# A change to a kernel

A Trainium2 kernel in raw Bass for eight cores. Each change is traced through the code before it is run; then its result is given, and at the end why.

## The inputs

The reference program's inputs, by name, type and shape, before any split over the cores:

~~~text
L0_attn_a_x: float32 [8, 2048, 1024]
L0_attn_a_Wq: float32 [1024, 1024]
L0_attn_a_Wk: float32 [1024, 1024]
L0_attn_a_Wv: float32 [1024, 1024]
L0_attn_b_norm1_w: float32 [1024]
L0_attn_b_Wq: float32 [1024, 1024]
L0_attn_b_Wk: float32 [1024, 1024]
L0_attn_b_Wv: float32 [1024, 1024]
L0_attn_b_beta_w: float32 [1024, 1]
L0_attn_b_beta_b: float32 [1]
L0_attn_b_Wo: float32 [1024, 1024]
L0_attn_b_alpha_logit: float32 [1024]
L0_attn_b_norm2_w: float32 [1024]
L0_attn_b_w_gate: float32 [1024, 2048]
L0_attn_b_w_up: float32 [1024, 2048]
L0_attn_b_w_down: float32 [2048, 1024]
L0_ffn_w_router: float32 [1024]
L0_ffn_W1: float32 [1024, 4096]
L0_ffn_b1: float32 [4096]
L0_ffn_W2: float32 [4096, 1024]
L0_ffn_b2: float32 [1024]
~~~

## The kernel

This version passes the check below. Parts that the changes do not touch are left out, as marked.

~~~python
import numpy as np
import ml_dtypes
from contextlib import ExitStack
import concourse.bass as bass
import concourse.mybir as mybir
from concourse.bass_utils import run_bass_kernel_spmd
F32 = mybir.dt.float32
BF16 = mybir.dt.bfloat16
I32 = mybir.dt.int32
AF = mybir.ActivationFunctionType
ALU = mybir.AluOpType
AX = mybir.AxisListType.X
BF = ml_dtypes.bfloat16
P = 128
B = 8
T = 2048
D = 1024
HID = 2048
FF = 4096
GAMMA = 0.96875
C2 = 256
# ... lines 22 to 28 stand in the diff
NSLOT = 8
NPE = 7
def build_consts():
    c = {}
    c['ident16'] = np.eye(P, dtype=np.float32).astype(BF)
    c['ident32'] = np.eye(P, dtype=np.float32)
    c['ones32'] = np.ones((P, P), dtype=np.float32)
    jj = np.arange(P)[:, None]
    ii = np.arange(P)[None, :]
    c['mask_jle'] = (jj <= ii).astype(np.float32).astype(BF)
    c['mask_gt'] = (jj > ii).astype(np.float32).astype(BF)
# ... lines 40 to 48 stand in the diff
    mean_scale = [-1.0 if bi in DVE_STATS else -32.0 for bi in range(B)]
    c['mean_scale'] = np.tile(np.array(mean_scale, dtype=np.float32), (P, 1))
    return c
SIGNALS = [
# ... lines 53 to 126 left out
    [('v0_score', 1), ('v1_score', 1)],
    [('v0_sdiag', 4), ('v1_sdiag', 4)],
# ... lines 129 to 147 stand in the diff
    [('v0_h1mm', 64), ('v1_h1mm', 64)],
    [('v0_gelu', 64), ('v1_gelu', 64)],
# ... lines 150 to 161 left out
    [('zrow', 16)],
    [('v0_ldw1', 64), ('v1_ldw1', 64)],
# ... lines 164 to 170 stand in the diff
    def __init__(self, nc, es):
        self.nc = nc
        self.es = es
    def sb(self, name, shape, dtype):
        return self.es.enter_context(self.nc.sbuf_tensor(name, list(shape), dtype))
    def ps(self, name, shape, dtype=F32):
        return self.es.enter_context(self.nc.psum_tensor(name, list(shape), dtype))
def build_nc():
    consts = build_consts()
    nc = bass.Bass('TRN2', target_bir_lowering=False)
    x_all = nc.dram_tensor('x_all', [B, T, D], F32, kind='ExternalInput').ap()
    wD = {}
    for nm, shape in [('aWq', [D, D]), ('aWk', [D, D]), ('aWv', [D, D]), ('f_router', [1, D]), ('fW1', [D, FF]), ('fb1', [P, FF // P]), ('fW2', [FF, D]), ('fb2', [1, D]), ('b_n1', [P, D // P]), ('bWq', [D, D]), ('bWk', [D, D]), ('bWv', [D, D]), ('b_betaw', [P, D // P]), ('b_betab', [1, 1]), ('bWo', [D, D]), ('b_alpha', [P, D // P]), ('b_n2', [P, D // P]), ('b_gate', [D, HID]), ('b_up', [D, HID]), ('b_down', [HID, D])]:
        wD[nm] = nc.dram_tensor(nm, shape, F32, kind='ExternalInput').ap()
    cD = {}
    for nm, arr in consts.items():
# ... lines 187 to 193 stand in the diff
    es = ExitStack()
    with es:
        b = Mem(nc, es)
        emit(b, consts, cD, wD, x_all, out, sel_dram, upd_dram, y_dram)
    return nc
def emit(b, consts, cD, wD, x_all, out, sel_dram, upd_dram, y_dram):
# ... lines 200 to 208 left out
    def sem(name):
        return handles[name]
    def at(name, count):
        return bases[name] + count
    def total(name):
        return totals[name]
    bc_reg = nc.gpsimd.alloc_register('bc_reg')
    bc2_reg = nc.gpsimd.alloc_register('bc2_reg')
    bcz_reg = nc.gpsimd.alloc_register('bcz_reg')
    x_tok = b.sb('x_tok', (P, NT * D), F32)
    cS = {}
    for nm, arr in consts.items():
        dt = BF16 if arr.dtype == BF else F32
        cS[nm] = b.sb('cs_' + nm, arr.shape, dt)
    st = {nm: b.sb('st_' + nm, (P, NT), F32) for nm in ['rstd', 'nmr', 'rstd1']}
    ag2 = b.sb('st_ag2', (P, 2 * NT), F32)
# ... lines 225 to 231 stand in the diff
    w_sel = b.sb('w_sel', (P, 8), F32)
    fb1_s = b.sb('fb1_s', (P, FF // P), F32)
# ... lines 234 to 246 left out
    m_rec, m_score, m_dot, m_a1, m_a2, m_red, m_nb, m_cum = (coef[:, k * NT:(k + 1) * NT] for k in range(8))
    arena = (nc.sbuf_base + 31) // 32 * 32
    def at_kib(name, shape, dtype, kib):
        return nc.alloc_sbuf_tensor_at(name, list(shape), dtype, offset=arena + int(kib * 1024))
# ... lines 251 to 257 left out
    dot_scrs = [[dot_scr[:, 0:D], dot_scr[:, D:2 * D]], [m_rot[0][:, :], m_rot[1][:, :]]]
    r_bcs = [at_kib('r_bc', (P, D), F32, 120), at_kib('r_bc1', (P, D), F32, 130.25)]
    b2_bcs = [at_kib('b2_bc', (P, D), F32, 124), at_kib('b2_bc1', (P, D), F32, 84)]
    bwk = at_kib('bwk', (P, ND * D), BF16, 100)
    bwv = at_kib('bwv', (P, ND * D), BF16, 116)
    MOD_AT = [dict(xn=0, acc=0, sel_fm=34, w1=50, sel_tok=66, h1q=66, w2=84, sdg=100, cmp=108),
# ... lines 264 to 269 stand in the diff
        pa = [es_ps.enter_context(nc.psum_tensor(f'{name}_a{i}', [P, 512], F32)) for i in range(6)]
        pr = es_ps.enter_context(nc.psum_tensor(f'{name}_r', [P, 1024], F32))
        es_ps.close()
        return pa, pr
    def center_router(v, r_bc):
        v.tensor_reduce(out=m_red[:, 0:1], in_=r_bc[:, :], axis=AX, op=ALU.add)
        v.drain()
        v.tensor_scalar(out=m_red[:, 0:1], in0=m_red[:, 0:1], scalar1=-1.0 / D, scalar2=None, op0=ALU.mult)
        v.drain()
        v.tensor_scalar(out=r_bc[:, :], in0=r_bc[:, :], scalar1=m_red[:, 0:1], scalar2=None, op0=ALU.add)
        v.drain()
    def router_dot_tile(v, inv, tt, i):
        v.scalar_tensor_tensor(out=dot_scrs[inv][i % 2], in0=x_tok[:, tt * D:(tt + 1) * D], scalar=1.0, in1=r_bcs[inv][:, :],
                               op0=ALU.mult, op1=ALU.mult, accum_out=m_dot[:, tt:tt + 1])
        if i % 2 == 1:
            v.drain()
    def emit_attn_a():
# ... lines 287 to 352 left out
        def attn_a_gpsimd(g):
            g.reg_mov(bc_reg, T // 2 - 1)
            g.reg_mov(bc2_reg, T - 1)
            g.reg_mov(bcz_reg, T // 2)
            for nm in consts:
                g.dma_start(out=cS[nm][:, :], in_=cD[nm]).then_inc(sem('ld_c'), 16)
# ... lines 359 to 361 left out
            for gi in range(NGRP):
                g.wait_ge(sem('a_coef'), at('a_coef', gi + 1))
                for j in range(4):
# ... lines 365 to 369 left out
                    g.tensor_scalar(out=diag_of(n), in0=cS['ident32'][:, :], scalar1=coef[:, n:n + 1], scalar2=1.0,
                                    op0=ALU.mult, op1=ALU.mult).then_inc(sem('a_diag'), 1)
# ... lines 372 to 380 left out
            for i in range(NT - 2):
# ... lines 382 to 386 left out
                g.dma_start(out=x_tok[:, tt * D:(tt + 1) * D], in_=x_all[0, tt * P:(tt + 1) * P, :],
                            accum_op=ALU.add).then_inc(sem(f'a_xadd{i % 4}'), 16)
            g.wait_ge(sem('a_xsum'), at('a_xsum', 2))
            g.dma_start(out=mod_buf[0]['w1'][:, :].rearrange('p (k n) -> p k n', k=ND),
                        in_=wD['fW1'].rearrange('(k p) n -> p k n', p=P)[:, :, 0:D]).then_inc(sem('v0_ldw1'), 16)
            g.dma_start(out=mod_buf[0]['w2'][:, :].rearrange('p (k n) -> p k n', k=ND),
# ... lines 393 to 468 left out
        def attn_a_tensor(t):
            t.wait_ge(sem('ld_c'), at('ld_c', total('ld_c')))
            t.wait_ge(sem('a_wvdiag'), at('a_wvdiag', 1))
            for dt in range(ND):
                ii = t.matmul(qps[:, dt * P:(dt + 1) * P], lhsT=cS['ones32'][:, :], rhs=wvd[:, dt * P:(dt + 1) * P],
# ... lines 474 to 489 left out
            def own_transpose(tt):
# ... lines 491 to 493 left out
                for dt in range(ND):
                    ii = t.transpose(out=trq[:, dt * P:(dt + 1) * P], in_=ownln[:, dt * P:(dt + 1) * P],
                                     identity=cS['ident16'][:, :])
# ... lines 497 to 510 left out
            def y_transpose(tt):
# ... lines 512 to 514 left out
                for dt in range(ND):
                    ii = t.transpose(out=try_[:, dt * P:(dt + 1) * P], in_=y16[:, dt * P:(dt + 1) * P],
                                     identity=cS['ident16'][:, :])
# ... lines 518 to 547 left out
        def attn_a_vector(v):
            for dt in (0, 1, 4, 5):
                if dt % 2 == 0:
                    v.wait_ge(sem(f'a_wv{dt // 2}'), at(f'a_wv{dt // 2}', 16))
                ii = v.tensor_reduce(out=wvs_col[:, dt:dt + 1], in_=wv32[:, dt * D:(dt + 1) * D], axis=AX, op=ALU.add)
            ii.then_inc(sem('a_wvsum_v'), 1)
            def tiles(gi):
                for j in range(4):
# ... lines 556 to 561 left out
                    v.scalar_tensor_tensor(out=scr_v[:, j % 2 * D:(j % 2 + 1) * D], in0=x_tile(n), scalar=1.0, in1=wvs_bc[:, :],
                                           op0=ALU.mult, op1=ALU.mult, accum_out=dotw[:, n:n + 1])
# ... lines 564 to 570 left out
            def coefs(gi):
                c0 = 4 * gi
                v.wait_ge(sem('a_stat'), at('a_stat', gi + 1))
                v.tensor_scalar(out=inv4[:, 0:4], in0=mv[:, 2 * c0 + 1:2 * c0 + 8:2], scalar1=1e-05, scalar2=None, op0=ALU.add)
                if gi % 2 == 0:
                    tt = gi // 2
                    v.tensor_scalar(out=nmean[:, tt:tt + 1], in0=mv[:, 2 * c0:2 * c0 + 1], scalar1=-1.0, scalar2=None, op0=ALU.mult)
# ... lines 578 to 580 left out
                v.tensor_tensor(out=coef[:, c0:c0 + 4], in0=dotw[:, c0:c0 + 4], in1=inv8[:, c0:c0 + 4],
                                op=ALU.mult).then_inc(sem('a_coef'), 1)
                v.drain()
            def mean_term(tt):
                c0 = B * tt
                v.tensor_tensor(out=aw8[:, 0:B], in0=coef[:, c0:c0 + B], in1=cS['mean_scale'][:, :], op=ALU.mult)
                v.drain()
                v.scalar_tensor_tensor(out=aw8[:, B:2 * B], in0=mv[:, 2 * c0:2 * c0 + 16:2], scalar=1.0, in1=aw8[:, 0:B],
                                       op0=ALU.mult, op1=ALU.mult, accum_out=nbias[:, tt:tt + 1])
# ... lines 590 to 594 left out
            def y_finish(tt):
# ... lines 596 to 600 left out
                for h in range(2):
                    ii = v.scalar_tensor_tensor(out=y16[:, h * 512:(h + 1) * 512], in0=yps[tt % 2][:, h * 512:(h + 1) * 512],
                                                scalar=nbias[:, tt:tt + 1], in1=z_of(tt)[:, h * 512:(h + 1) * 512], op0=ALU.add, op1=ALU.add)
# ... lines 604 to 609 left out
            v.wait_ge(sem('ld_c'), at('ld_c', total('ld_c')))
            v.drain()
            for dt in range(ND):
                ii = v.tensor_scalar(out=wvd[:, dt * P:(dt + 1) * P], in0=cS['ident32'][:, :], scalar1=wvs_col[:, dt:dt + 1],
                                     scalar2=None, op0=ALU.mult)
            ii.then_inc(sem('a_wvdiag'), 1)
            v.wait_ge(sem('a_wvmm'), at('a_wvmm', 1))
            v.tensor_reduce(out=wvs_mean, in_=qps[:, :], axis=AX, op=ALU.add)
            v.drain()
            v.tensor_scalar(out=wvs_mean, in0=wvs_mean, scalar1=-1.0 / D, scalar2=None, op0=ALU.mult)
            v.drain()
            v.tensor_scalar(out=wvs_bc[:, :], in0=qps[:, :], scalar1=wvs_mean, scalar2=None, op0=ALU.add)
# ... lines 622 to 643 left out
            for c in range(ND):
                sc = s_fm[:, (c % 2) * T:(c % 2 + 1) * T]
                v.wait_ge(sem('a_mmm'), at('a_mmm', c + 1))
                v.tensor_tensor_scan(out=sc[:, 1:T], data0=decay[:, 1:T], data1=mps[c % 2][:, 1:T], initial=0.0,
                                     op0=ALU.mult, op1=ALU.add).then_inc(sem('a_scan'), 1)
# ... lines 649 to 651 left out
                for side in range(2):
                    tt = c + side * (NT // 2)
                    v.tensor_tensor(out=x_tok[:, tt * D:(tt + 1) * D], in0=x_tok[:, tt * D:(tt + 1) * D],
                                    in1=sc[:, side::2], op=ALU.mult).then_inc(sem('a_prod'), 1)
# ... lines 656 to 660 left out
            for side in range(2):
                tt = ND - 1 + side * (NT // 2)
                v.tensor_tensor(out=x_tok[:, tt * D:(tt + 1) * D], in0=x_tok[:, tt * D:(tt + 1) * D],
                                in1=x_last[:, side * D:(side + 1) * D], op=ALU.add).then_inc(sem('a_xsum'), 1)
# ... lines 665 to 672 left out
            v.tensor_scalar(out=ag2[:, 2 * NT - 2:2 * NT - 1], in0=ag2[:, 2 * NT - 2:2 * NT - 1], scalar1=1.0 / 32.0, scalar2=None, op0=ALU.mult)
# ... lines 674 to 700 left out
        for tt in (2 * j, 2 * j + 1):
            v.bn_stats(bn12[:, 12 * tt:12 * tt + 6], x_tok[:, tt * D:tt * D + 512])
            v.bn_stats(bn12[:, 12 * tt + 6:12 * tt + 12], x_tok[:, tt * D + 512:(tt + 1) * D])
    def norm_group_roots(v, g):
        v.drain()
        for tt in range(4 * g, 4 * g + 4):
# ... lines 707 to 709 left out
        v.tensor_scalar(out=ab_v8[:, 8 * g:8 * g + 4], in0=var4, scalar1=1e-05, scalar2=None, op0=ALU.add)
        v.tensor_scalar(out=ab_v8[:, 8 * g + 4:8 * g + 8], in0=var4, scalar1=1.0 + 1e-06, scalar2=1e-11, op0=ALU.mult, op1=ALU.add)
# ... lines 712 to 716 left out
    def norm_scales(v, g):
# ... lines 718 to 720 left out
        v.scalar_tensor_tensor(out=ab_nb[:, 4 * g:4 * g + 4], in0=mean4, scalar=-1.0, in1=ab_sq8[:, 8 * g:8 * g + 4],
                               op0=ALU.mult, op1=ALU.mult)
        v.tensor_copy(asc[:, 4 * g:4 * g + 4], ab_sq8[:, 8 * g + 4:8 * g + 8])
        v.scalar_tensor_tensor(out=bsc[:, 4 * g:4 * g + 4], in0=mean4, scalar=-1.0, in1=ab_sq8[:, 8 * g + 4:8 * g + 8],
                               op0=ALU.mult, op1=ALU.mult).then_inc(sem('ab_asc'), 1)
    def emit_mod(inv):
        V = f'v{inv}_'
        NQ4 = FF // D
        L = mod_buf[inv]
        xn, acc, sel_fm, sel_tok, h1q, w1, w2 = (L[k] for k in ('xn', 'acc', 'sel_fm', 'sel_tok', 'h1q', 'w1', 'w2'))
        sdg, cmp_ = L['sdg'], L['cmp']
        b2_bc = b2_bcs[inv]
# ... lines 733 to 743 stand in the diff
        selps = [es_ps.enter_context(nc.psum_tensor(V + f'selps{i}', [P, D], BF16)) for i in range(2)]
        pos = es_ps.enter_context(nc.psum_tensor(V + 'pos', [P, 512], F32))
        es_ps.close()
        es_ps = ExitStack()
        h1ps = [es_ps.enter_context(nc.psum_tensor(V + f'h1ps{i}', [P, 512], F32)) for i in range(4)]
        h2ps = [es_ps.enter_context(nc.psum_tensor(V + f'h2ps{i}', [P, 512], F32)) for i in range(4)]
# ... lines 750 to 761 stand in the diff
                            in_=wD['fW1'].rearrange('(k p) n -> p k n', p=P)[:, :, q * D:(q + 1) * D]).then_inc(sem(V + 'ldw1'), 16)
                g.wait_ge(sem(V + 'h2mm'), at(V + 'h2mm', 16 * q))
                g.dma_start(out=w2[:, :].rearrange('p (k n) -> p k n', k=ND),
# ... lines 765 to 772 left out
                if inv == 0 and q == 2:
                    g.wait_ge(sem(V + 'h2ev'), at(V + 'h2ev', 16))
# ... lines 775 to 781 stand in the diff
                        g.wait_ge(sem(V + 'xln'), at(V + 'xln', tt + 1))
                    if tt == 8:
                        g.wait_ge(sem(V + 'xln'), at(V + 'xln', NT))
                    g.indirect_dma_start(out=x_tok[:, tt * D:(tt + 1) * D], out_offset=None, in_=upd_dram.ap()[0:1 + P * min(tt + 1, 8), :],
                                         in_offset=bass.IndirectOffsetOnAxis(idx_add[:, tt:tt + 1], axis=0), bounds_check=bcz_reg,
                                         oob_is_err=True, compute_op=ALU.add).then_inc(sem(f'ab_xin{tt // 2}'), 16)
            else:
                g.wait_ge(sem(V + 'xst'), at(V + 'xst', 64))
                for rt in range(8):
                    g.wait_ge(sem(V + 'h2ev'), at(V + 'h2ev', 48 + 2 * rt + 2))
                    g.indirect_dma_start(out=out, out_offset=bass.IndirectOffsetOnAxis(idx_sel[:, rt:rt + 1], axis=0),
                                         in_=acc[:, rt * D:(rt + 1) * D], in_offset=None, bounds_check=bc2_reg, oob_is_err=True,
                                         compute_op=ALU.add).then_inc(sem(V + 'sadd'), 16)
# ... lines 795 to 805 stand in the diff
                    if rt >= 2:
                        s.wait_ge(sem(V + f'upd{rt % 2}'), at(V + f'upd{rt % 2}', 16 * (rt // 2)))
                    s.dma_start(out=upd_dram.ap()[1 + rt * P:1 + (rt + 1) * P, :], in_=acc[:, rt * D:(rt + 1) * D]).then_inc(sem(V + f'upd{rt % 2}'), 16)
# ... lines 809 to 814 stand in the diff
        @blk.vector
        def mod_vector(v):
# ... lines 817 to 819 left out
            v.tensor_scalar(out=m_rec[:, :], in0=ag2[:, 1::2], scalar1=1e-05, scalar2=None, op0=ALU.add)
# ... lines 821 to 824 left out
            v.tensor_tensor(out=m_score[:, :], in0=m_dot[:, :], in1=st['rstd'][:, :], op=ALU.mult).then_inc(sem(V + 'score'), 1)
            v.scalar_tensor_tensor(out=st['nmr'][:, :], in0=ag2[:, 0::2], scalar=mean_f, in1=st['rstd'][:, :], op0=ALU.mult, op1=ALU.mult)
            v.tensor_scalar(out=st['rstd1'][:, :], in0=st['rstd'][:, :], scalar1=1.0, scalar2=None, op0=ALU.add).then_inc(sem(V + 'nmr'), 1)
            v.drain()
            for g in range(4):
# ... lines 830 to 836 stand in the diff
                    v.wait_ge(sem(V + 'rks'), at(V + 'rks', J - 1))
                c0 = J % 2 * T
                n = T - (J + 1) * P
                ii = v.scalar_tensor_tensor(out=cmp_[:, c0:c0 + P], in0=bc[:, J * P:(J + 1) * P], scalar=m_score[:, J:J + 1],
                                            in1=cS['mask_jlt'][:, :], op0=ALU.is_le, op1=ALU.mult, accum_out=m_a2[:, J:J + 1])
                if n > 0:
                    ii = v.tensor_scalar(out=cmp_[:, c0 + P:c0 + P + n], in0=bc[:, (J + 1) * P:T], scalar1=m_score[:, J:J + 1],
                                         scalar2=None, op0=ALU.is_le, op1=ALU.add, accum_out=m_a1[:, J:J + 1])
                ii.then_inc(sem(V + 'cmp'), 1)
            def rank_finish(g):
                v.wait_ge(sem(V + 'rks'), at(V + 'rks', 4 * g + 4))
                lo, hi = 4 * g, 4 * g + 4
                cols = slice(lo, hi)
                v.tensor_tensor(out=m_nb[:, cols], in0=m_a1[:, cols], in1=m_a2[:, cols], op=ALU.add)
                for J in range(lo, hi):
                    v.tensor_reduce(out=m_red[:, J:J + 1], in_=rk[:, J:J + 16 * J + 1:16], axis=AX, op=ALU.add)
                v.drain()
                v.tensor_tensor(out=m_nb[:, cols], in0=m_nb[:, cols], in1=cS['nlater'][:, cols], op=ALU.subtract)
                v.drain()
                v.scalar_tensor_tensor(out=m_flag[:, cols], in0=m_red[:, cols], scalar=-(T // 2), in1=m_nb[:, cols], op0=ALU.add, op1=ALU.is_lt)
                v.drain()
                n = min(hi + 1, NT) - lo - 1
# ... lines 859 to 871 stand in the diff
            for J in range(NT):
# ... lines 873 to 889 stand in the diff
                q, u = divmod(m, 16)
                rt, h = divmod(u, 2)
                v.wait_ge(sem(V + 'h2mm'), at(V + 'h2mm', m + 1))
                a_ = acc[:, rt * D + h * 512:rt * D + (h + 1) * 512]
                if u == 0:
                    v.drain()
                if q == 0:
                    v.tensor_tensor(out=a_, in0=h2ps[m % 4][:, :], in1=b2_bc[:, h * 512:(h + 1) * 512],
                                    op=ALU.add).then_inc(sem(V + 'h2ev'), 1)
                else:
                    if q == 1 and h == 0:
                        v.wait_ge(sem(V + 'scl'), at(V + 'scl', rt + 1))
                    v.scalar_tensor_tensor(out=a_, in0=h2ps[m % 4][:, :], scalar=w_sel[:, rt:rt + 1], in1=a_,
                                           op0=ALU.mult, op1=ALU.add).then_inc(sem(V + 'h2ev'), 1)
# ... lines 904 to 906 left out
        def mod_scalar(s):
# ... lines 908 to 910 left out
            s.activation(out=meta_w, in_=m_score[:, :], func=AF.Sigmoid)
            s.wait_ge(sem(V + 'nmr'), at(V + 'nmr', 1))
            for tt in range(NT):
                s.activation(out=xn[:, tt * SELW:tt * SELW + D], in_=x_tok[:, tt * D:(tt + 1) * D], func=AF.Identity,
                             scale=st['rstd'][:, tt:tt + 1], bias=st['nmr'][:, tt:tt + 1]).then_inc(sem(V + 'xn'), 1)
            for tt in range(NT):
# ... lines 917 to 925 stand in the diff
                             bias=fb1_s[:, q * 8 + ft:q * 8 + ft + 1]).then_inc(sem(V + 'gelu'), 1)
                if q == 1 and u >= 8:
                    rt = u - 8
                    s.wait_ge(sem(V + 'h2ev'), at(V + 'h2ev', 2 * rt + 2))
                    s.activation(out=acc[:, rt * D:(rt + 1) * D], in_=acc[:, rt * D:(rt + 1) * D], func=AF.Identity,
                                 scale=w_sel[:, rt:rt + 1]).then_inc(sem(V + 'scl'), 1)
        @blk.tensor
        def mod_tensor(t):
# ... lines 934 to 937 left out
            for g in range(4):
                t.wait_ge(sem(V + 'sdiag'), at(V + 'sdiag', g + 1))
                t.matmul(bc[:, g * 512:(g + 1) * 512], lhsT=cS['ones32'][:, :], rhs=sdg[:, g * 512:(g + 1) * 512],
                         start=True, stop=True).then_inc(sem(V + 'bc'), 1)
            def positions(g):
                t.wait_ge(sem(V + 'flag'), at(V + 'flag', g + 1))
                t.matmul(pos[:, 4 * g:4 * g + 4], lhsT=cS['mask_jlt'][:, :], rhs=m_flag[:, 4 * g:4 * g + 4], start=True, stop=False)
                t.matmul(pos[:, 4 * g:4 * g + 4], lhsT=cS['ones32'][:, :], rhs=m_cum[:, 4 * g:4 * g + 4],
                         start=False, stop=True).then_inc(sem(V + 'pos'), 1)
            for J in range(NT):
                c0 = J % 2 * T
                t.wait_ge(sem(V + 'cmp'), at(V + 'cmp', J + 1))
                if J >= 4 and J % 4 == 0:
                    positions(J // 4 - 1)
                for I in range(J, NT):
                    ii = t.matmul(rk[:, J * 16 + I:J * 16 + I + 1], lhsT=cmp_[:, c0 + (I - J) * P:c0 + (I - J + 1) * P],
# ... lines 954 to 967 stand in the diff
                    n = 16 * q + u
                    h, ft = divmod(u, 8)
# ... lines 970 to 972 left out
                        t.wait_ge(sem(V + 'gelu'), at(V + 'gelu', n - 3))
                    for dt in range(ND):
# ... lines 975 to 980 stand in the diff
                    rt, h = divmod(u, 2)
                    if u % 8 == 0:
# ... lines 983 to 985 left out
                    for ff in range(8):
                        ii = t.matmul(h2ps[m % 4][:, :], lhsT=h1q[:, ff * D + rt * P:ff * D + (rt + 1) * P],
                                      rhs=w2[:, ff * D + h * 512:ff * D + (h + 1) * 512], start=ff == 0, stop=ff == 7)
# ... lines 989 to 992 left out
    es_mtr.enter_context(nc.psum_tensor('ab_mpad', [P, T], F32))
    mtr = [es_mtr.enter_context(nc.psum_tensor(f'ab_mtr{i}', [P, D], BF16)) for i in range(2)]
    es_mtr.close()
    def m_group_sums(v, lo, hi):
        v.drain()
        for tt in range(lo, hi):
            v.bn_aggr(ag2[:, 2 * tt:2 * tt + 2], bn12[:, 12 * tt:12 * tt + 12])
        v.drain()
        v.tensor_tensor(out=ab_ms[:, lo:hi], in0=ag2[:, 2 * lo:2 * hi:2], in1=ag2[:, 2 * lo:2 * hi:2], op=ALU.mult)
        v.drain()
        v.scalar_tensor_tensor(out=ab_ms[:, lo:hi], in0=ag2[:, 2 * lo + 1:2 * hi:2], scalar=1e-06, in1=ab_ms[:, lo:hi],
                               op0=ALU.add, op1=ALU.add)
# ... lines 1005 to 1015 left out
    def m_transpose(t, tt):
# ... lines 1017 to 1019 left out
        for dt in range(ND):
            ii = t.transpose(out=mtr[tt % 2][:, dt * P:(dt + 1) * P], in_=m_rot[tt % 2][:, dt * P:(dt + 1) * P],
                             identity=cS['ident16'][:, :])
        ii.then_inc(sem('ab_m_htr'), 1)
    def m_evict(v, tt):
        v.wait_ge(sem('ab_m_htr'), at('ab_m_htr', tt + 1))
        v.tensor_tensor(out=xfm16[:, :].rearrange('p (dt t) -> p dt t', dt=ND)[:, :, tt * P:(tt + 1) * P],
                        in0=mtr[tt % 2][:, :].rearrange('p (dt t) -> p dt t', dt=ND),
                        in1=n2w.unsqueeze(2).to_broadcast([P, ND, P]), op=ALU.mult).then_inc(sem('ab_m_hev'), 1)
    def emit_attnb():
        V = 'ab_'
# ... lines 1031 to 1063 left out
        def fm_sb(buf, sb, dt, lo=0, hi=512):
# ... lines 1065 to 1128 left out
        def attn_b_vector(v):
            def h_evict(tt):
                v.wait_ge(sem(V + 'htr'), at(V + 'htr', tt + 1))
                sb, tl = divmod(tt, 4)
                v.tensor_tensor(out=h_fm[:, sb * 4096:(sb + 1) * 4096].rearrange('p (dt t) -> p dt t', dt=ND)[:, :, tl * P:(tl + 1) * P],
                                in0=htr[tt % 2][:, :].rearrange('p (dt t) -> p dt t', dt=ND),
                                in1=n1w.unsqueeze(2).to_broadcast([P, ND, P]), op=ALU.mult).then_inc(sem(V + 'hev'), 1)
# ... lines 1136 to 1157 left out
            v.tensor_scalar(out=ab_eb[:, :], in0=ab_asig[:, :], scalar1=-1.0, scalar2=1.0, op0=ALU.mult, op1=ALU.add)
# ... lines 1159 to 1161 left out
            for c in range(ND):
                v.wait_ge(sem(V + 'vmm'), at(V + 'vmm', c + 1))
                v.tensor_tensor_scan(out=v_fm[:, c * T:(c + 1) * T], data0=ab_eb[:, c:c + 1].to_broadcast([P, T]), data1=big[c % 2][:, :],
                                     initial=0.0, op0=ALU.mult, op1=ALU.add).then_inc(sem(V + 'vscan'), 1)
            v.wait_ge(sem(V + 'wo_ld'), at(V + 'wo_ld', 16))
            for dt in range(ND):
                ii = v.tensor_scalar(out=bwo[:, dt * D:(dt + 1) * D], in0=bwo[:, dt * D:(dt + 1) * D], scalar1=ab_asig[:, dt:dt + 1],
                                     scalar2=None, op0=ALU.mult)
# ... lines 1170 to 1172 left out
            for g in range(4):
                v.wait_ge(sem(V + 'dgmm'), at(V + 'dgmm', g + 1))
                for q in range(4):
                    k = 4 * g + q
                    v.scalar_tensor_tensor(out=inv_p[:, k * P:(k + 1) * P], in0=dgram[g][:, q * P:(q + 1) * P], scalar=1.0,
                                           in1=cS['ident32'][:, :], op0=ALU.mult, op1=ALU.mult, accum_out=ab_ss[:, k:k + 1])
# ... lines 1179 to 1184 left out
            v.scalar_tensor_tensor(out=ab_negc, in0=ab_q2[:, :], scalar=-1.0, in1=ab_beta[:, :], op0=ALU.mult, op1=ALU.mult)
            v.drain()
            for k in range(NT):
                ii = v.scalar_tensor_tensor(out=inv_p[:, k * P:(k + 1) * P], in0=dgram[k // 4][:, k % 4 * P:(k % 4 + 1) * P],
                                            scalar=ab_negc[:, k:k + 1], in1=cS['mask_gt'][:, :], op0=ALU.mult, op1=ALU.mult)
            ii.then_inc(sem(V + 'P0'), 1)
            v.drain()
            for g, kind, lev in INV:
                cols = slice(g * 512, (g + 1) * 512)
                k = 6 * g + lev
                if kind == 'T':
                    v.wait_ge(sem(V + 'invT'), at(V + 'invT', g + 1))
                    v.tensor_copy(inv_pt, bank0h[:, :])
                    v.tensor_tensor(out=inv_mt[:, cols].rearrange('p (q t) -> p q t', q=4), in0=bank0h[:, :].rearrange('p (q t) -> p q t', q=4),
                                    in1=cS['ident16'][:, :].unsqueeze(1).to_broadcast([P, 4, P]), op=ALU.add).then_inc(sem(V + 'invTe'), 1)
                elif kind == 'A':
                    v.wait_ge(sem(V + 'invA'), at(V + 'invA', k))
                    ii = v.tensor_copy(inv_p[:, cols], bankA[:, :])
# ... lines 1203 to 1205 left out
                else:
                    v.wait_ge(sem(V + 'invC'), at(V + 'invC', k))
                    v.drain()
                    v.tensor_tensor(out=inv_mt[:, cols], in0=bankC[:, :], in1=inv_mt[:, cols], op=ALU.add).then_inc(sem(V + 'invCe'), 1)
# ... lines 1210 to 1527 left out
    def emit_mlp():
        V = 'ab_'
        NTB = NT // 4
        psA, psR = stage_psum('mlp')
        @blk.vector
        def mlp_vector(v):
# ... lines 1534 to 1546 left out
            for fh in range(2):
                for tb in range(NTB):
                    gidx = fh * NTB + tb
# ... lines 1550 to 1556 left out
                    for ttl in range(4):
                        v.wait_ge(sem(V + 'm_dmm'), at(V + 'm_dmm', 4 * gidx + ttl + 1))
# ... lines 1559 to 1562 left out
                        for nh in range(2):
                            src = psA[4 + ttl % 2][:, 0:512] if nh == 0 else psR[:, ttl % 2 * 512:ttl % 2 * 512 + 512]
                            v.tensor_tensor(out=x_tok[:, tt * D + nh * 512:tt * D + (nh + 1) * 512], in0=src, in1=x_tok[:, tt * D + nh * 512:tt * D + (nh + 1) * 512], op=ALU.add).then_inc(sem(V + 'm_xadd'), 1)
# ... lines 1566 to 1570 left out
        def mlp_scalar(s):
            m_group_root(s, 14, 15)
            m_normalize(s, 14)
            for fh in range(2):
                for tb in range(NTB):
                    gidx = fh * NTB + tb
# ... lines 1577 to 1586 left out
        def mlp_tensor(t):
            for fh in range(2):
                t.wait_ge(sem(V + f'wg{fh}'), at(V + f'wg{fh}', 16))
                for tb in range(NTB):
                    gidx = fh * NTB + tb
# ... lines 1592 to 1616 left out
                    for ttl in range(4):
# ... lines 1618 to 1620 left out
                        for nh in range(2):
                            dst = psA[4 + ttl % 2][:, 0:512] if nh == 0 else psR[:, ttl % 2 * 512:ttl % 2 * 512 + 512]
                            for ff in range(ND):
                                if ttl == 0 and nh == 0:
                                    t.wait_ge(sem(V + 'm_pev'), at(V + 'm_pev', gidx * ND + ff + 1))
# ... lines 1626 to 1628 left out
        def mlp_gpsimd(g):
# ... lines 1630 to 1649 left out
            for tt in range(NT):
# ... lines 1651 to 1661 left out
                g.dma_start(out=x_tok[:, tt * D:(tt + 1) * D], in_=y_dram[tt * P:(tt + 1) * P, :],
                            accum_op=ALU.add).then_inc(sem(V + f'pk{tt % 4}'), 16)
# ... lines 1664 to 1686 left out
~~~

## The check

Each version is built for the chip and then run in the instruction-level simulator with its race detector on. The run must end, and the outputs must be finite and agree with the reference within bounds. A version can fail by a data race, a semaphore race, a deadlock, NaN or inf, wrong values, a read of memory that it has not written, or a refusal by the build. The simulator fills memory that was never written with NaN and refuses most reads of bytes that still belong to an earlier tile.

## Change 1, to the kernel above

~~~diff
--- before.py
+++ after.py
@@ -22,7 +22,7 @@
 NT = T // P
 ND = D // P
 NDC = T // C2
-SELW = D + 4
+SELW = D + 2
 DVE_STATS = (0, 4)
 NGRP = 2 * NT
 NUNIT = 4 * NT
@@ -40,9 +40,15 @@
     c['mask_jlt'] = (jj < ii).astype(np.float32).astype(BF)
     c['ones16'] = np.ones((P, 1), dtype=np.float32).astype(BF)
     tok = np.arange(P)[:, None] + P * np.arange(NT)[None, :]
-    c['tokid'] = tok.astype(np.float32)
     c['nlater'] = (T - 1 - tok).astype(np.float32)
     c['tokbig'] = (2 * T + tok).astype(np.float32)
+    c['lane16'] = np.tile(np.arange(P, dtype=np.float32), (P, 1)).astype(BF)
+    perm = np.zeros((P, 32), dtype=np.float32)
+    perm[:, 0:8] = np.arange(8)
+    perm[:, 8:15] = P * np.arange(1, 8)
+    perm[:, 15:31] = P * np.arange(NT)
+    perm[:, 31] = np.arange(P)
+    c['perm'] = perm
     c['nident16'] = (-np.eye(P, dtype=np.float32)).astype(BF)
     c['eps_ln'] = np.full((P, 1), 1e-05, dtype=np.float32)
     c['eps_rms'] = np.full((P, 1), 1e-06, dtype=np.float32)
@@ -129,19 +135,25 @@
     [('v0_bc', 4), ('v1_bc', 4)],
     [('v0_cmp', 16), ('v1_cmp', 16)],
     [('v0_rks', 16), ('v1_rks', 16)],
-    [('v0_idx', 4), ('v1_idx', 4)],
+    [('v0_oneh', 16), ('v1_oneh', 16)],
+    [('v0_rowmm', 1), ('v1_rowmm', 1)],
+    [('v0_rows', 1), ('v1_rows', 1)],
     [('v0_flag', 4), ('v1_flag', 4)],
     [('v0_pos', 4), ('v1_pos', 4)],
-    [('v0_gidx', 4)],
+    [('v0_gidx', 1)],
     [('v0_xn', 16), ('v1_xn', 16)],
-    [('v0_scat0', 64), ('v1_scat0', 64)],
-    [('v0_scat1', 64), ('v1_scat1', 64)],
-    [('v0_scat2', 64), ('v1_scat2', 64)],
-    [('v0_scat3', 64), ('v1_scat3', 64)],
-    [('v0_selld0', 16), ('v1_selld0', 16)],
-    [('v0_selld1', 16), ('v1_selld1', 16)],
-    [('v0_selld2', 16), ('v1_selld2', 16)],
-    [('v0_selld3', 16), ('v1_selld3', 16)],
+    [('v0_xnst0', 64), ('v1_xnst0', 64)],
+    [('v0_xnst1', 64), ('v1_xnst1', 64)],
+    [('v0_xnst2', 64), ('v1_xnst2', 64)],
+    [('v0_xnst3', 64), ('v1_xnst3', 64)],
+    [('v0_gat0', 16), ('v1_gat0', 16)],
+    [('v0_gat1', 16), ('v1_gat1', 16)],
+    [('v0_gat2', 16), ('v1_gat2', 16)],
+    [('v0_gat3', 16), ('v1_gat3', 16)],
+    [('v0_gat4', 16), ('v1_gat4', 16)],
+    [('v0_gat5', 16), ('v1_gat5', 16)],
+    [('v0_gat6', 16), ('v1_gat6', 16)],
+    [('v0_gat7', 16), ('v1_gat7', 16)],
     [('v0_selt', 8), ('v1_selt', 8)],
     [('v0_selev', 8), ('v1_selev', 8)],
     [('v0_meta', 1), ('v1_meta', 1)],
@@ -164,7 +176,7 @@
     [('v0_ldw2', 64), ('v1_ldw2', 64)],
     [('v0_ldr', 16), ('v1_ldr', 16)],
     [('v0_ldb2', 16), ('v1_ldb2', 16)],
-    [('ld_c', 224)],
+    [('ld_c', 240)],
     [('ld_fb1', 16)],
 ]
 class Mem:
@@ -187,7 +199,7 @@
         dt = BF16 if arr.dtype == BF else F32
         cD[nm] = nc.dram_tensor('c_' + nm, list(arr.shape), dt, kind='ExternalInput').ap()
     out = nc.dram_tensor('out', [T, D], F32, kind='ExternalOutput').ap()
-    sel_dram = nc.dram_tensor('sel_dram', [T // 2, SELW // 2], F32)
+    sel_dram = nc.dram_tensor('sel_dram', [T, SELW // 2], F32)
     y_dram = nc.dram_tensor('y_dram', [T, D], F32)
     upd_dram = nc.dram_tensor('upd_dram', [T // 2 + 1, D], F32)
     cD['zrow'] = nc.dram_tensor('c_zrow', [1, D], F32, kind='ExternalInput').ap()
@@ -225,7 +237,6 @@
     yag = b.sb('yst_ag', (P, 256), F32)
     swv_tmp = b.sb('swv_tmp', (1, 1), F32)
     bt16 = b.sb('ab_bt16', (P, ND), BF16)
-    idx_tok = b.sb('idx_tok', (P, NT), I32)
     idx_add = b.sb('idx_add', (P, NT), I32)
     m_flag = b.sb('m_flag', (P, NT), BF16)
     idx_sel = b.sb('idx_sel', (P, 8), I32)
@@ -264,6 +275,9 @@
               dict(xn=34, acc=34, sel_fm=0, w1=98, sel_tok=66.25, h1q=66.25, w2=114, sdg=16, cmp=24)]
     MOD_SHAPE = dict(xn=((P, NT * SELW), BF16), acc=((P, 8 * D), F32), sel_fm=((P, ND * D), BF16), w1=((P, ND * D), BF16),
                      sel_tok=((P, 8 * SELW), BF16), h1q=((P, 8 * D), BF16), w2=((P, ND * D), BF16), sdg=((P, T), F32), cmp=((P, 2 * T), BF16))
+    for at_ in MOD_AT:
+        at_.update(onehot=at_['sdg'], rowv=at_['sdg'] + 4, prm=at_['sdg'] + 5)
+    MOD_SHAPE.update(onehot=((P, NT * P), BF16), rowv=((P, 16 * NT), BF16), prm=((P, 18 * NT), F32))
     mod_buf = [{nm: at_kib(f'm{inv}_{nm}', MOD_SHAPE[nm][0], MOD_SHAPE[nm][1], kib) for nm, kib in MOD_AT[inv].items()} for inv in range(2)]
     def stage_psum(name):
         es_ps = ExitStack()
@@ -733,11 +747,13 @@
         mean_f = -32.0 if inv == 0 else -1.0
         selv = sel_dram.ap()
         xn32 = xn.bitcast(F32)
-        xni = xn.bitcast(I32)
-        meta_w = xn32[:, :].rearrange('p (tt e) -> p tt e', tt=NT)[:, :, 513]
-        meta_i = xni[:, :].rearrange('p (tt e) -> p tt e', tt=NT)[:, :, 512]
-        sel_i = sel_tok.bitcast(I32)[:, :].rearrange('p (c e) -> p c e', c=8)[:, :, 512]
-        sel_w = sel_tok.bitcast(F32)[:, :].rearrange('p (c e) -> p c e', c=8)[:, :, 513]
+        meta_w = xn32[:, :].rearrange('p (tt e) -> p tt e', tt=NT)[:, :, 512]
+        sel32 = sel_tok.bitcast(F32)
+        sel_w = sel32[:, :].rearrange('p (c e) -> p c e', c=8)[:, :, 512]
+        onehot, rowv, prm = L['onehot'], L['rowv'], L['prm']
+        val_p, val_t = rowv[:, 0:8 * NT], rowv[:, 8 * NT:16 * NT]
+        prm_oh, prm_ge = prm[:, 0:8 * NT], prm[:, 8 * NT:15 * NT]
+        prm_pos, prm_col, prm_lane = (prm[:, (15 + k) * NT:(16 + k) * NT] for k in range(3))
         es_ps = ExitStack()
         bc = es_ps.enter_context(nc.psum_tensor(V + 'bc', [P, T], F32))
         rk = es_ps.enter_context(nc.psum_tensor(V + 'rk', [P, 512], F32))
@@ -750,12 +766,13 @@
         es_ps.close()
         @blk.gpsimd
         def mod_gpsimd(g):
-            for tt in range(NT):
-                g.wait_ge(sem(V + 'idx'), at(V + 'idx', tt // 4 + 1))
-                g.wait_ge(sem(V + 'xn'), at(V + 'xn', tt + 1))
-                g.indirect_dma_start(out=selv, out_offset=bass.IndirectOffsetOnAxis(idx_tok[:, tt:tt + 1], axis=0),
-                                     in_=xn32[:, tt * SELW // 2:(tt + 1) * SELW // 2], in_offset=None, bounds_check=bc_reg,
-                                     oob_is_err=False).then_inc(sem(V + f'scat{tt // 4}'), 16)
+            for j in range(4):
+                g.wait_ge(sem(V + f'xnst{j}'), at(V + f'xnst{j}', 64))
+            g.wait_ge(sem(V + 'rows'), at(V + 'rows', 1))
+            for c in range(8):
+                g.indirect_dma_start(out=sel32[:, c * SELW // 2:(c + 1) * SELW // 2], out_offset=None, in_=selv,
+                                     in_offset=bass.IndirectOffsetOnAxis(idx_sel[:, c:c + 1], axis=0), bounds_check=bc2_reg,
+                                     oob_is_err=True).then_inc(sem(V + f'gat{c}'), 16)
             for q in range(1, NQ4):
                 g.wait_ge(sem(V + 'h1mm'), at(V + 'h1mm', 16 * q))
                 g.dma_start(out=w1[:, :].rearrange('p (k n) -> p k n', k=ND),
@@ -775,7 +792,7 @@
                     g.dma_start(out=bwv[:, :].rearrange('p (k n) -> p k n', k=ND), in_=wD['bWv'].rearrange('(k p) n -> p k n', p=P)).then_inc(sem('ab_wv_ld'), 16)
             if inv == 0:
                 g.wait_ge(sem('zrow'), at('zrow', 16))
-                g.wait_ge(sem(V + 'gidx'), at(V + 'gidx', 4))
+                g.wait_ge(sem(V + 'gidx'), at(V + 'gidx', 1))
                 for tt in range(NT):
                     if tt < 8:
                         g.wait_ge(sem(V + f'upd{tt % 2}'), at(V + f'upd{tt % 2}', 16 * (tt // 2 + 1)))
@@ -795,11 +812,10 @@
                 g.wait_ge(sem(V + 'sadd'), at(V + 'sadd', 128))
         @blk.sync
         def mod_sync(s):
-            for j in range(4):
-                s.wait_ge(sem(V + f'scat{j}'), at(V + f'scat{j}', 64))
-            for j in range(4):
-                s.dma_start(out=sel_tok.bitcast(F32)[:, j * SELW:(j + 1) * SELW].rearrange('p (c e) -> p c e', c=2),
-                            in_=selv[2 * j * P:2 * (j + 1) * P, :].rearrange('(c p) e -> p c e', p=P)).then_inc(sem(V + f'selld{j}'), 16)
+            for tt in range(NT):
+                s.wait_ge(sem(V + 'xn'), at(V + 'xn', tt + 1))
+                s.dma_start(out=selv[tt * P:(tt + 1) * P, :],
+                            in_=xn32[:, tt * SELW // 2:(tt + 1) * SELW // 2]).then_inc(sem(V + f'xnst{tt // 4}'), 16)
             if inv == 0:
                 for rt in range(8):
                     s.wait_ge(sem(V + 'h2ev'), at(V + 'h2ev', 48 + 2 * rt + 2))
@@ -809,6 +825,8 @@
             else:
                 dv = out.rearrange('(tt p) d -> p tt d', p=P)
                 xv = x_tok[:, :].rearrange('p (tt d) -> p tt d', tt=NT)
+                for c in range(8):
+                    s.wait_ge(sem(V + f'gat{c}'), at(V + f'gat{c}', 16))
                 for j in range(4):
                     s.wait_ge(sem(V + 'xln'), at(V + 'xln', 4 * (j + 1)))
                     s.dma_start(out=dv[:, 4 * j:4 * j + 4, :], in_=xv[:, 4 * j:4 * j + 4, :]).then_inc(sem(V + 'xst'), 16)
@@ -830,7 +848,6 @@
                 v.tensor_tensor(out=sdg[:, g * 512:(g + 1) * 512].rearrange('p (q t) -> p q t', q=4),
                                 in0=cS['ident32'][:, :].unsqueeze(1).to_broadcast([P, 4, P]),
                                 in1=m_score[:, 4 * g:4 * g + 4].unsqueeze(2).to_broadcast([P, 4, P]), op=ALU.mult).then_inc(sem(V + 'sdiag'), 1)
-            v.tensor_copy(meta_i, cS['tokid'][:, :])
             def rank_step(J):
                 v.wait_ge(sem(V + 'bc'), at(V + 'bc', 4))
                 if J >= 2:
@@ -859,13 +876,31 @@
                 v.tensor_tensor_scan(out=m_cum[:, lo + 1:lo + 1 + n], data0=cS['ones32'][:, 0:n], data1=m_flag[:, lo:lo + n],
                                      initial=m_cum[:, lo:lo + 1], op0=ALU.mult, op1=ALU.add).then_inc(sem(V + 'flag'), 1)
                 v.scalar_tensor_tensor(out=m_nb[:, cols], in0=m_flag[:, cols], scalar=0.0, in1=cS['tokbig'][:, cols], op0=ALU.is_equal, op1=ALU.mult)
-            def place(g):
-                cols = slice(4 * g, 4 * g + 4)
-                v.wait_ge(sem(V + 'pos'), at(V + 'pos', g + 1))
+            def token_rows():
+                perm = cS['perm']
+                v.wait_ge(sem(V + 'pos'), at(V + 'pos', 4))
                 v.drain()
-                v.tensor_tensor(out=idx_tok[:, cols], in0=pos[:, cols], in1=m_nb[:, cols], op=ALU.add).then_inc(sem(V + 'idx'), 1)
+                v.tensor_tensor(out=prm_pos, in0=pos[:, 0:NT], in1=m_nb[:, :], op=ALU.add)
+                v.drain()
+                v.tensor_tensor(out=prm_ge.rearrange('p (t k) -> p t k', t=NT), in0=prm_pos.unsqueeze(2).to_broadcast([P, NT, 7]),
+                                in1=perm[:, 8:15].unsqueeze(1).to_broadcast([P, NT, 7]), op=ALU.is_ge)
+                v.drain()
+                v.tensor_reduce(out=prm_col, in_=prm_ge.rearrange('p (t k) -> p t k', t=NT), axis=AX, op=ALU.add)
+                v.drain()
+                v.scalar_tensor_tensor(out=prm_lane, in0=prm_col, scalar=-float(P), in1=prm_pos, op0=ALU.mult, op1=ALU.add)
+                v.tensor_tensor(out=prm_oh.rearrange('p (t k) -> p t k', t=NT), in0=prm_col.unsqueeze(2).to_broadcast([P, NT, 8]),
+                                in1=perm[:, 0:8].unsqueeze(1).to_broadcast([P, NT, 8]), op=ALU.is_equal)
+                v.drain()
+                v.tensor_scalar(out=val_p, in0=prm_oh, scalar1=perm[:, 31:32], scalar2=None, op0=ALU.mult)
+                v.tensor_tensor(out=val_t.rearrange('p (t k) -> p t k', t=NT), in0=prm_oh.rearrange('p (t k) -> p t k', t=NT),
+                                in1=perm[:, 15:31].unsqueeze(2).to_broadcast([P, NT, 8]), op=ALU.mult)
+                for tt in range(NT):
+                    v.tensor_scalar(out=onehot[:, tt * P:(tt + 1) * P], in0=cS['lane16'][:, :], scalar1=prm_lane[:, tt:tt + 1],
+                                    scalar2=None, op0=ALU.is_equal).then_inc(sem(V + 'oneh'), 1)
+                v.wait_ge(sem(V + 'rowmm'), at(V + 'rowmm', 1))
+                v.tensor_copy(idx_sel[:, :], rk[:, 256:264]).then_inc(sem(V + 'rows'), 1)
                 if inv == 0:
-                    v.scalar_tensor_tensor(out=idx_add[:, cols], in0=pos[:, cols], scalar=1.0, in1=m_flag[:, cols],
+                    v.scalar_tensor_tensor(out=idx_add[:, :], in0=pos[:, 0:NT], scalar=1.0, in1=m_flag[:, :],
                                            op0=ALU.add, op1=ALU.mult).then_inc(sem(V + 'gidx'), 1)
             v.memset(m_a1[:, NT - 1:NT], 0.0)
             v.memset(m_cum[:, 0:1], 0.0)
@@ -873,17 +908,14 @@
                 rank_step(J)
                 if J >= 4 and J % 4 == 0:
                     rank_finish(J // 4 - 1)
-                if J >= 4 and J % 4 == 1:
-                    place(J // 4 - 1)
             rank_finish(3)
-            place(3)
+            token_rows()
             sfm = sel_fm[:, :].rearrange('p (dt r) -> p dt r', dt=ND)
             for c in range(8):
                 v.wait_ge(sem(V + 'selt'), at(V + 'selt', c + 1))
                 v.tensor_copy(sfm[:, :, c * P:(c + 1) * P], selps[c % 2][:, :].rearrange('p (dt r) -> p dt r', dt=ND)).then_inc(sem(V + 'selev'), 1)
-            for j in range(4):
-                v.wait_ge(sem(V + f'selld{j}'), at(V + f'selld{j}', 16))
-            v.tensor_copy(idx_sel[:, :], sel_i)
+            for c in range(8):
+                v.wait_ge(sem(V + f'gat{c}'), at(V + f'gat{c}', 16))
             v.tensor_copy(w_sel[:, :], sel_w).then_inc(sem(V + 'meta'), 1)
             v.wait_ge(sem(V + 'ldb2'), at(V + 'ldb2', 16))
             for m in range(64):
@@ -917,9 +949,10 @@
                 s.activation(out=x_tok[:, tt * D:(tt + 1) * D], in_=x_tok[:, tt * D:(tt + 1) * D], func=AF.Identity,
                              scale=st['rstd1'][:, tt:tt + 1], bias=st['nmr'][:, tt:tt + 1]).then_inc(sem(V + 'xln'), 1)
             s.wait_ge(sem('ld_fb1'), at('ld_fb1', 16))
-            s.wait_ge(sem(V + 'meta'), at(V + 'meta', 1))
             for n in range(64):
                 q, u = divmod(n, 16)
+                if n == 24:
+                    s.wait_ge(sem(V + 'meta'), at(V + 'meta', 1))
                 h, ft = divmod(u, 8)
                 s.wait_ge(sem(V + 'h1mm'), at(V + 'h1mm', n + 1))
                 s.activation(out=h1q[:, ft * D + h * 512:ft * D + (h + 1) * 512], in_=h1ps[n % 4][:, :], func=AF.Gelu_apprx_tanh,
@@ -954,14 +987,22 @@
                                   rhs=cS['ones16'][:, :], start=True, stop=True)
                 ii.then_inc(sem(V + 'rks'), 1)
             positions(3)
-            for c in range(8):
-                t.wait_ge(sem(V + f'selld{c // 2}'), at(V + f'selld{c // 2}', 16))
+            for tt in range(NT):
+                t.wait_ge(sem(V + 'oneh'), at(V + 'oneh', tt + 1))
+                t.matmul(rk[:, 256:264], lhsT=onehot[:, tt * P:(tt + 1) * P], rhs=val_p[:, 8 * tt:8 * (tt + 1)], start=tt == 0, stop=False)
+                ii = t.matmul(rk[:, 256:264], lhsT=onehot[:, tt * P:(tt + 1) * P], rhs=val_t[:, 8 * tt:8 * (tt + 1)],
+                              start=False, stop=tt == NT - 1)
+            ii.then_inc(sem(V + 'rowmm'), 1)
+            def sel_transpose(c):
+                t.wait_ge(sem(V + f'gat{c}'), at(V + f'gat{c}', 16))
                 if c >= 2:
                     t.wait_ge(sem(V + 'selev'), at(V + 'selev', c - 1))
                 for dt in range(ND):
                     ii = t.transpose(out=selps[c % 2][:, dt * P:(dt + 1) * P], in_=sel_tok[:, c * SELW + dt * P:c * SELW + (dt + 1) * P],
                                      identity=cS['ident16'][:, :])
                 ii.then_inc(sem(V + 'selt'), 1)
+            for c in range(4):
+                sel_transpose(c)
             for q in range(NQ4):
                 t.wait_ge(sem(V + 'ldw1'), at(V + 'ldw1', 16 * (q + 1)))
                 for u in range(16):
@@ -975,6 +1016,8 @@
                         ii = t.matmul(h1ps[n % 4][:, :], lhsT=w1[:, dt * D + ft * P:dt * D + (ft + 1) * P],
                                       rhs=sel_fm[:, dt * D + h * 512:dt * D + (h + 1) * 512], start=dt == 0, stop=dt == ND - 1)
                     ii.then_inc(sem(V + 'h1mm'), 1)
+                    if q == 0 and 1 <= u <= 4:
+                        sel_transpose(u + 3)
                 t.wait_ge(sem(V + 'ldw2'), at(V + 'ldw2', 16 * (q + 1)))
                 for u in range(16):
                     m = 16 * q + u
~~~

### Trace

1. The hunks, in the diff's order.
- `SELW` goes from `D + 4` to `D + 2`, so 1028 becomes 1026 bf16.
- Constants: `tokid` goes, `lane16` and `perm` come.
- Semaphores: `idx`, `scat*` and `selld*` go. `oneh`, `rowmm`, `rows`, `xnst*` and `gat*` come, and `gidx` drops to 1.
- `ld_c` goes to 240.
- `sel_dram` grows to T rows.
- `idx_tok` is removed.
- `onehot`, `rowv` and `prm` are placed over `sdg`.
- The views `meta_w` and `sel_w` move to f32 column 512.
- GpSimd gathers eight chunks of `sel_tok` instead of scattering, and waits for `gidx` 1.
- Sync stores `xn` in token order, and in inv 1 also waits for `gat*`.
- Vector loses the `meta_i` copy. `place` becomes `token_rows`, and the `meta` copy waits for `gat*`.
- Scalar's `meta` wait moves from before the gelu loop to `n == 24`.
- Tensor gains the `rk[:, 256:264]` matmuls, and transposes 4 to 7 move into the q = 0 matmul loop.

2. Counts. One constant goes and two come, so 14 loads of 16 (224) become 15 (240), which agrees. `xnst{tt // 4}` gets four increments of 16 = 64. `gat{c}` gets 16 each. `oneh` gets 16, and `rowmm`, `rows` and `gidx` get one each. All match the table.

3. Space over `sdg`. In inv 0 `sdg` is at 100 KiB and holds P x 2048 f32 = 8 KiB, up to `cmp` at 108. `onehot` takes 2048 x 2 = 4096 B (100 to 104), `rowv` 256 x 2 = 512 B at 104, and `prm` 288 x 4 = 1152 B at 105. They do not overlap one another. Can they overwrite `sdg` before its read? The bc matmuls read `sdg`, and `rank_step` waits for `bc` 4 before `token_rows` writes. That closes it. `xn` is 16 x 1026 x 2 = 32832 B, under the 34 KiB where `sel_fm` starts.

4. Token rows by hand. For a selected token at position 300, `prm_ge` counts thresholds 128 and 256, so `prm_col` = 2 and the lane is 300 - 256 = 44. The one-hot row puts p + 128·tt into row 44, column 2. Values up to 127 and multiples of 128 up to 1920 are exact in bf16, and the sum is formed in fp32 PSUM. An unselected token has `m_nb` of at least 4096, so its column is 7 and its lane is at least 4096 - 896 = 3200. No lane matches, and it adds nothing. Drains stand before each dependent Vector read. `val_p` and `val_t` precede the `oneh` increments on the Vector queue, which the Trainium skill gives as strict FIFO.

5. PSUM accumulation in rk. Does `start=tt == 0` harm the rank columns? It clears the written bits of the bank, not the data (the Trainium skill's PSUM page). The rank sums are finished and read by `rank_finish(3)` before `oneh` rises. The later 31 matmuls accumulate in the same eight columns. `idx_sel` is copied after `rowmm`. No Vector read of this bank overlaps a Tensor write.

6. DRAM path. Sync stores tile tt after `xn` tt+1. GpSimd waits for all four `xnst` at 64 and then for `rows`, so each gather reads stored rows with a written index. `meta_w` is written by Scalar before the first `xn` activation on the same queue, so the stored column 512 is present. Each gather has its own semaphore, so a full 16 means that chunk has landed.

7. Is there a deadlock from the interleaving? Tensor at n = 4 waits for `gelu` at n - 3 = 1. Vector's `meta` needs `selev` 8, which needs transpose 7, issued after u = 4. Had the `meta` wait stayed before the loop, Scalar would have blocked; at `n == 24` it does not. Transpose c waits for `selev` c - 1, the copy out of the same `selps` slot. Chunks 0 to 3 feed h = 0, that is u = 0 to 7, and chunks 4 to 7 feed u = 8 onward. The wait lines 970 to 972 are left out. No cycle appears in the printed lines.

8. What else did the early `meta` wait protect? `sel_tok` and `h1q` share an address: 66 KiB in inv 0, 66.25 KiB in inv 1. Gelu n writes `h1q[:, ft * D + h * 512:...]`. For n = 0 that is elements 0 to 511, for n = 1 elements 1024 to 1535, for n = 4 elements 4096 to 4607, for n = 7 elements 7168 to 7679.

9. Transposes against those writes. Chunk c's data starts at element 1026c: chunk 4 covers 4104 to 5127, chunk 7 covers 7182 to 8205. Gelu 4 waits for `h1mm` 5, issued after transposes 4 to 6. Transpose 7 follows u = 4, but gelu 7 waits for `h1mm` 8, issued after it. The Trainium skill says matmuls start and complete in program order, and a transpose is a matmul with a mode set. Gelu 1 to 3 touch chunks 0 to 3, already transposed. The image data closes safely.

10. The weight column against those writes. `sel_w` is f32 column 512 of each chunk, so bf16 elements 1026c + 1024 and the next one. Chunk 0 is at 1024 and 1025, chunk 1 at 2050, chunk 2 at 3076, chunk 3 at 4102, up to chunk 6 at 7180. Each falls inside a gelu target: n = 1 writes 1024 to 1535, n = 2 writes 2048 to 2559, n = 7 writes 7168 to 7679. Only chunk 7, at 8206, lies beyond the 8192 elements of `h1q`.

11. Who orders the read `v.tensor_copy(w_sel[:, :], sel_w)`? It follows all eight `selev` copies on Vector. The last of these waits for `selt` 8, which comes after transpose 7, which follows u = 4. Scalar's gelu 1 needs only `h1mm` 2, from u = 1, plus its place in Scalar's queue. The only Scalar wait on the copy is now `if n == 24`. So gelu 1 to 7 are not held behind the copy. In the other direction, the copy is behind gelu 0 only, through Tensor's `gelu` wait at n = 4. Nothing printed orders gelu 1's write with the Vector read. Usually the write comes first, and the weights of most selected tokens become gelu values.

12. Remaining places. `idx_add` reads `pos` before the `selev` copies on the same queue, ahead of `h2ps[3]`. In inv 1, Sync's `gat` waits keep the `out` store behind the gathers. No further fault appears.

13. Weighing. Counts, indices, PSUM and deadlock close. The unordered pair of step 11, Scalar writing `h1q` and Vector reading `sel_w` in the same SBUF bytes, exists on every schedule in both invocations. The race detector should report it before wrong weights reach an output comparison. The forecast is a data race.

Verdict before the run: it fails with a data race (chance of passing: 4 in 100).

### Result

The version read memory that it had not written, or went out of bounds.

~~~text
RuntimeError: Attempt to read data for sbuf tensor m0_sel_tok_62 (id: 63) accessed memory that's potentially conflicting with
  - m0_h1q_63 (line 261, 
~~~

## Trying a fix

Steps 10 and 11 found this fault: the read of `m0_sel_tok_62` is likely the `sel_w` copy, refused where gelu wrote `m0_h1q_63`. The message is cut after line 261. The copy must precede gelu 1 yet not wait for transpose 7; it needs only the eight gathers.

~~~diff
--- before.py
+++ after.py
@@ -913,9 +913,9 @@
             sfm = sel_fm[:, :].rearrange('p (dt r) -> p dt r', dt=ND)
             for c in range(8):
+                v.wait_ge(sem(V + f'gat{c}'), at(V + f'gat{c}', 16))
+            v.tensor_copy(w_sel[:, :], sel_w).then_inc(sem(V + 'meta'), 1)
+            for c in range(8):
                 v.wait_ge(sem(V + 'selt'), at(V + 'selt', c + 1))
                 v.tensor_copy(sfm[:, :, c * P:(c + 1) * P], selps[c % 2][:, :].rearrange('p (dt r) -> p dt r', dt=ND)).then_inc(sem(V + 'selev'), 1)
-            for c in range(8):
-                v.wait_ge(sem(V + f'gat{c}'), at(V + f'gat{c}', 16))
-            v.tensor_copy(w_sel[:, :], sel_w).then_inc(sem(V + 'meta'), 1)
             v.wait_ge(sem(V + 'ldb2'), at(V + 'ldb2', 16))
             for m in range(64):
@@ -950,8 +950,7 @@
                              scale=st['rstd1'][:, tt:tt + 1], bias=st['nmr'][:, tt:tt + 1]).then_inc(sem(V + 'xln'), 1)
             s.wait_ge(sem('ld_fb1'), at('ld_fb1', 16))
+            s.wait_ge(sem(V + 'meta'), at(V + 'meta', 1))
             for n in range(64):
                 q, u = divmod(n, 16)
-                if n == 24:
-                    s.wait_ge(sem(V + 'meta'), at(V + 'meta', 1))
                 h, ft = divmod(u, 8)
                 s.wait_ge(sem(V + 'h1mm'), at(V + 'h1mm', n + 1))
~~~

Scalar now waits for `meta` before any gelu, so every weight is read before `h1q` is written, in both invocations. `meta` rests on the gathers alone, which need `xnst` and `rows` and no transpose, so no cycle closes. Counts and space stay the same. The remaining risk is that transposes 4 to 7 are ordered against gelu only through `h1mm`, or that a later stage hides a fault. A pass is likely. Chance of passing: 83 in 100.

The patched version passed the check.

The run confirms the cure: all weights are copied before any gelu writes `h1q`; the patched version was not run on a chip. The try's "yet not wait for transpose 7" asks too much: Tensor's wait at n = 4 needs only gelu 0, so transpose 7 can be issued while Scalar waits for `meta` just before gelu 1. By the printed lines the copy could have stayed in its place with that wait at `n == 1`; this was not run, and lines 970 to 972 are left out. The patch adds more order than needed. Gelu 0 touches no weight but now waits, and even chunk 0's `sfm` copy waits for all eight gathers, so the overlap of late gathers with those copies is given up. Neither hunk was tested alone. Both invocations share the code, so no other place needs mending.

## Why change 1 failed

The fault is a missing order between the weight copy and gelus 1 to 7. It was reported by the simulator's refusal, which the message shows for `m0_sel_tok` and `m0_h1q`: most reads are refused where the bytes now hold another tensor's data, even where, as here, both tensors were placed at that address on purpose.

Before change 1, Scalar waited for `meta` ahead of its gelu loop, and Vector raised `meta` only with the weight copy.

A chip would be harmed as well (not run): no printed wait orders the writes of gelus 1 to 7 with this copy, and the Trainium skill's overview calls unsynchronised access a real hazard. Gelu output could then serve as routing weights.

The trace in hindsight. Steps 8 to 11 reached the cause. Step 13 went wrong: "The race detector should report it before wrong weights reach an output comparison." It weighed the race only against wrong values and left out the check's separate refusal of a read of bytes that hold another tile's data. `sel_tok` and `h1q` are two `at_kib` tensors on one address, and step 11 itself says "Usually the write comes first". Those two facts lead to that refusal.

Step 12's "No further fault appears" left one overlap untried. `selps` and `h2ps` reuse PSUM after `es_ps.close()`, and the old wait indirectly kept gelus, and so h2 matmuls, behind all `selev` copies. In the patched version `meta` comes before those copies and no longer does this. The waits that would are left out; the patched version passed, so no fault is shown there.

To carry over. When a wait is moved later, list every read it ordered, including small metadata columns, against writers of any tensor at the same address. If the two names differ, weigh the simulator's ownership refusal beside the race detector.
